# Product-key attention: projecting three tiles ahead, key transposes moved to PSUM bank 2, and row maxima and output adds moved to other points of the step

A Trainium2 kernel in raw Bass, reviewed for correctness before it was run.

## The reference

~~~python
import numpy as np
import jax
import jax.numpy as jnp
def _softmax(x, axis=-1):
    return jax.nn.softmax(x, axis=axis)
def _gelu(x):
    return jax.nn.gelu(x, approximate=True)
def _silu(x):
    return jax.nn.silu(x)
def _sigmoid(x):
    return jax.nn.sigmoid(x)
def _layernorm(x, axis=-1, eps=1e-05):
    m = jnp.mean(x, axis=axis, keepdims=True)
    v = jnp.var(x, axis=axis, keepdims=True)
    return (x - m) / jnp.sqrt(v + eps)
def _scatter_add(tgt, idx, src, axis=0):
    return tgt.at[idx].add(src)
def _segment_sum(src, seg, n):
    return jax.ops.segment_sum(src, seg, n)
kernel_name = 'mk_adj_ffn_d2_adj_r2_713ed9'
def setup_inputs(seed: int=0):
    np.random.seed(seed)
    _w = jnp.asarray
    def _rec_inputs():
        import jax
        import jax.numpy as jnp
        _gk = jax.random.key(seed)
        x = -0.0005207 + 1.001 * jax.random.normal(jax.random.fold_in(_gk, 1), (2048, 128), jnp.float32)
        _a = jax.random.bernoulli(jax.random.fold_in(_gk, 2), 0.00195312, (2048, 2048))
        _a = jnp.logical_or(_a, jnp.swapaxes(_a, -1, -2))
        _a = jnp.logical_or(_a, jnp.eye(2048, dtype=bool))
        adj = _a.astype(jnp.int32)
        return (x, adj)
    x, adj = _rec_inputs()
    def _L0_gnn_setup():
        import jax, jax.numpy as jnp
        import numpy as np
        MIN_NORM = 1e-15
        EPS = 1e-07
        MASK_FILL = -9000000000000000.0
        def logmap0(x, c):
            K = 1.0 / c
            sqrtK = K ** 0.5
            y = x[:, 1:]
            y_norm = jnp.clip(jnp.linalg.norm(y, axis=-1, keepdims=True), MIN_NORM)
            theta = jnp.clip(x[:, :1] / sqrtK, 1.0 + EPS)
            res = sqrtK * jnp.arccosh(theta) * y / y_norm
            return jnp.concatenate([jnp.zeros_like(x[:, :1]), res], axis=1)
        def proj(x, c):
            K = 1.0 / c
            y = x[:, 1:]
            x0 = jnp.sqrt(K + jnp.sum(y * y, axis=-1, keepdims=True))
            return jnp.concatenate([x0, y], axis=1)
        def expmap0(u, c):
            K = 1.0 / c
            sqrtK = K ** 0.5
            x = u[:, 1:]
            x_norm = jnp.clip(jnp.linalg.norm(x, axis=-1, keepdims=True), MIN_NORM)
            theta = x_norm / sqrtK
            res = jnp.concatenate([sqrtK * jnp.cosh(theta), sqrtK * jnp.sinh(theta) * x / x_norm], axis=1)
            return proj(res, c)
        key = jax.random.key(seed)
        k1, k2, k3, k4, k5 = jax.random.split(key, 5)
        N, D_in, D_out = (4096, 128, 128)
        x = jax.random.normal(k1, (N, D_in), dtype=jnp.float32)
        adj = jax.random.randint(k2, (N, N), 0, 2, dtype=jnp.int32)
        W_gcn = jax.random.normal(k3, (D_in - 1, D_out - 1), dtype=jnp.float32)
        std_w = 1.414 * (2.0 / (D_out + D_out)) ** 0.5
        W_att = jax.random.normal(k4, (D_out, D_out), dtype=jnp.float32) * std_w
        std_a = 1.414 * (2.0 / (2 * D_out + 1)) ** 0.5
        a_att = jax.random.normal(k5, (2 * D_out, 1), dtype=jnp.float32) * std_a
        return {'x': x, 'adj': adj, 'k': 1, 'W_gcn': W_gcn, 'W_att': W_att, 'a_att': a_att}
    _L0_gnn_all = _L0_gnn_setup()
    _L0_gnn_in = {k: v for k, v in _L0_gnn_all.items() if k in ('W_gcn', 'W_att', 'a_att')}
    del _L0_gnn_all
    def _L0_ffn_setup():
        import jax, jax.numpy as jnp
        import numpy as np
        EPS = 1e-08
        key = jax.random.key(seed)
        kx, kw, kb = jax.random.split(key, 3)
        B, S, K, N = (64, 2048, 128, 128)
        x = jax.random.normal(kx, (B, S, K), dtype=jnp.float32)
        bound_w = np.sqrt(6.0 / K) / np.sqrt(1.0 + 5.0)
        weight = jax.random.uniform(kw, (N, K), dtype=jnp.float32, minval=-bound_w, maxval=bound_w)
        bound_b = 1.0 / np.sqrt(K)
        bias = jax.random.uniform(kb, (N,), dtype=jnp.float32, minval=-bound_b, maxval=bound_b)
        return {'x': x, 'weight': weight, 'bias': bias}
    _L0_ffn_all = _L0_ffn_setup()
    _L0_ffn_in = {k: v for k, v in _L0_ffn_all.items() if k in ('weight', 'bias')}
    del _L0_ffn_all
    def _L1_gnn_setup():
        import jax, jax.numpy as jnp
        import numpy as np
        ALPHA = 0.2
        NEG_INF = -9000000000000000.0
        key = jax.random.key(seed)
        k1, k2, k3, k4 = jax.random.split(key, 4)
        N, F_in, F_out = (4096, 128, 128)
        x = jax.random.normal(k1, (N, F_in), dtype=jnp.float32)
        adj = jax.random.randint(k2, (N, N), 0, 2, dtype=jnp.int32)
        W = jax.random.normal(k3, (F_in, F_out), dtype=jnp.float32) * (1.0 / np.sqrt(F_in))
        a = jax.random.normal(k4, (2 * F_out, 1), dtype=jnp.float32) * 0.05
        return {'x': x, 'adj': adj, 'W': W, 'a': a}
    _L1_gnn_all = _L1_gnn_setup()
    _L1_gnn_in = {k: v for k, v in _L1_gnn_all.items() if k in ('W', 'a')}
    del _L1_gnn_all
    def _L1_ffn_setup():
        import jax, jax.numpy as jnp
        import numpy as np
        DIM = 128
        HEADS = 8
        NUM_KEYS = 128
        NUM_KV = NUM_KEYS ** 2
        PK_TOPK = 16
        FINAL_TOPK = 16
        DIM_KEY = DIM // 2
        P = 2
        def _pk(x, Wq_pk, pk_keys):
            b, n, _ = x.shape
            q = (x @ Wq_pk).reshape(b, n, P, HEADS, DIM_KEY).transpose(2, 0, 1, 3, 4)
            sim = jnp.einsum('pbnhd,pkhd->pbnhk', q, pk_keys)
            scores, idx = jax.lax.top_k(sim, PK_TOPK)
            idx0 = idx[0]
            idx1 = idx[1] * NUM_KEYS
            index = (idx0[..., :, None] + idx1[..., None, :]).reshape(b, n, HEADS, PK_TOPK * PK_TOPK)
            score = (scores[0][..., :, None] + scores[1][..., None, :]).reshape(b, n, HEADS, PK_TOPK * PK_TOPK)
            final_scores, pk_idx = jax.lax.top_k(score, FINAL_TOPK)
            final_indices = jnp.take_along_axis(index, pk_idx, axis=-1)
            final_scores = jax.nn.softmax(final_scores, axis=-1)
            return (final_scores, final_indices)
        key = jax.random.key(seed)
        ks = jax.random.split(key, 7)
        b, n = (2, 512)
        std = 0.02
        x = jax.random.normal(ks[0], (b, n, DIM), dtype=jnp.float32)
        Wq_pk = jax.random.normal(ks[1], (DIM, P * HEADS * DIM_KEY), dtype=jnp.float32) * std
        pk_keys = jax.random.normal(ks[2], (P, NUM_KEYS, HEADS, DIM_KEY), dtype=jnp.float32) * std
        Wq = jax.random.normal(ks[3], (DIM, HEADS * DIM), dtype=jnp.float32) * std
        keys_table = jax.random.normal(ks[4], (NUM_KV * HEADS, DIM), dtype=jnp.float32) * std
        values_table = jax.random.normal(ks[5], (NUM_KV * HEADS, DIM), dtype=jnp.float32) * std
        Wo = jax.random.normal(ks[6], (DIM * HEADS, DIM), dtype=jnp.float32) * std
        return {'x': x, 'Wq_pk': Wq_pk, 'pk_keys': pk_keys, 'Wq': Wq, 'keys_table': keys_table, 'values_table': values_table, 'Wo': Wo}
    _L1_ffn_all = _L1_ffn_setup()
    _L1_ffn_in = {k: v for k, v in _L1_ffn_all.items() if k in ('Wq_pk', 'pk_keys', 'Wq', 'keys_table', 'values_table', 'Wo')}
    del _L1_ffn_all
    return {'x': x, 'adj': adj, 'L0_gnn_W_gcn': _L0_gnn_in['W_gcn'], 'L0_gnn_W_att': _L0_gnn_in['W_att'], 'L0_gnn_a_att': _L0_gnn_in['a_att'], 'L0_ffn_weight': _L0_ffn_in['weight'], 'L0_ffn_bias': _L0_ffn_in['bias'], 'L1_gnn_W': _L1_gnn_in['W'], 'L1_gnn_a': _L1_gnn_in['a'], 'L1_ffn_Wq_pk': _L1_ffn_in['Wq_pk'], 'L1_ffn_pk_keys': _L1_ffn_in['pk_keys'], 'L1_ffn_Wq': _L1_ffn_in['Wq'], 'L1_ffn_keys_table': _L1_ffn_in['keys_table'], 'L1_ffn_values_table': _L1_ffn_in['values_table'], 'L1_ffn_Wo': _L1_ffn_in['Wo']}
def reference(x, adj, L0_gnn_W_gcn, L0_gnn_W_att, L0_gnn_a_att, L0_ffn_weight, L0_ffn_bias, L1_gnn_W, L1_gnn_a, L1_ffn_Wq_pk, L1_ffn_pk_keys, L1_ffn_Wq, L1_ffn_keys_table, L1_ffn_values_table, L1_ffn_Wo):
    import jax
    import jax.numpy as jnp
    def _L0_gnn_ref(x, adj, k, W_gcn, W_att, a_att):
        import jax, jax.numpy as jnp
        import numpy as np
        MIN_NORM = 1e-15
        EPS = 1e-07
        MASK_FILL = -9000000000000000.0
        def logmap0(x, c):
            K = 1.0 / c
            sqrtK = K ** 0.5
            y = x[:, 1:]
            y_norm = jnp.clip(jnp.linalg.norm(y, axis=-1, keepdims=True), MIN_NORM)
            theta = jnp.clip(x[:, :1] / sqrtK, 1.0 + EPS)
            res = sqrtK * jnp.arccosh(theta) * y / y_norm
            return jnp.concatenate([jnp.zeros_like(x[:, :1]), res], axis=1)
        def proj(x, c):
            K = 1.0 / c
            y = x[:, 1:]
            x0 = jnp.sqrt(K + jnp.sum(y * y, axis=-1, keepdims=True))
            return jnp.concatenate([x0, y], axis=1)
        def expmap0(u, c):
            K = 1.0 / c
            sqrtK = K ** 0.5
            x = u[:, 1:]
            x_norm = jnp.clip(jnp.linalg.norm(x, axis=-1, keepdims=True), MIN_NORM)
            theta = x_norm / sqrtK
            res = jnp.concatenate([sqrtK * jnp.cosh(theta), sqrtK * jnp.sinh(theta) * x / x_norm], axis=1)
            return proj(res, c)
        c = float(k)
        N = x.shape[0]
        logx = logmap0(x, c)
        Wx = logx[:, 1:] @ W_gcn
        tmp = jnp.concatenate([jnp.zeros((N, 1), x.dtype), Wx], axis=1)
        fun7 = proj(expmap0(tmp, c), c)
        h_in = logmap0(fun7, c)
        h = h_in @ W_att
        F_ = h.shape[1]
        e = h @ a_att[:F_] + (h @ a_att[F_:]).T
        att = jnp.where(adj > 0, e, MASK_FILL)
        att = jax.nn.softmax(att, axis=1)
        h_prime = att @ h
        emb = jax.nn.elu(h_prime)
        emb = proj(emb, c)
        out = expmap0(jax.nn.sigmoid(logmap0(emb, c)), c)
        return out
    def _L0_ffn_ref(x, weight, bias):
        import jax, jax.numpy as jnp
        import numpy as np
        EPS = 1e-08
        orig_shape = x.shape
        K = weight.shape[1]
        xf = x.reshape(-1, K)
        log_x = jnp.log(jnp.abs(xf) + EPS)
        x_sign = jnp.sign(xf)
        log_w = jnp.log(jnp.abs(weight) + EPS)
        w_sign = jnp.sign(weight)
        mx = jnp.max(log_x, axis=-1, keepdims=True)
        mw = jnp.max(log_w, axis=-1, keepdims=True)
        acc = jnp.einsum('mk,nk->mn', jnp.exp(log_x - mx), jnp.exp(log_w - mw))
        log_out = jnp.log(acc) + mx + mw.T
        out_sign = jnp.sign(jnp.einsum('mk,nk->mn', x_sign, w_sign))
        out = out_sign * jnp.exp(log_out) + bias
        return out.reshape(orig_shape[:-1] + (weight.shape[0],))
    def _L1_gnn_ref(x, adj, W, a):
        import jax, jax.numpy as jnp
        import numpy as np
        ALPHA = 0.2
        NEG_INF = -9000000000000000.0
        h = x @ W
        F_out = h.shape[1]
        a1 = a[:F_out, 0]
        a2 = a[F_out:, 0]
        s1 = h @ a1
        s2 = h @ a2
        e = jax.nn.leaky_relu(s1[:, None] + s2[None, :], negative_slope=ALPHA)
        scores = jnp.where(adj > 0, e, NEG_INF)
        attention = jax.nn.softmax(scores, axis=1)
        h_prime = attention @ h
        return jax.nn.elu(h_prime)
    def _L1_ffn_ref(x, Wq_pk, pk_keys, Wq, keys_table, values_table, Wo):
        import jax, jax.numpy as jnp
        import numpy as np
        DIM = 128
        HEADS = 8
        NUM_KEYS = 128
        NUM_KV = NUM_KEYS ** 2
        PK_TOPK = 16
        FINAL_TOPK = 16
        DIM_KEY = DIM // 2
        P = 2
        def _pk(x, Wq_pk, pk_keys):
            b, n, _ = x.shape
            q = (x @ Wq_pk).reshape(b, n, P, HEADS, DIM_KEY).transpose(2, 0, 1, 3, 4)
            sim = jnp.einsum('pbnhd,pkhd->pbnhk', q, pk_keys)
            scores, idx = jax.lax.top_k(sim, PK_TOPK)
            idx0 = idx[0]
            idx1 = idx[1] * NUM_KEYS
            index = (idx0[..., :, None] + idx1[..., None, :]).reshape(b, n, HEADS, PK_TOPK * PK_TOPK)
            score = (scores[0][..., :, None] + scores[1][..., None, :]).reshape(b, n, HEADS, PK_TOPK * PK_TOPK)
            final_scores, pk_idx = jax.lax.top_k(score, FINAL_TOPK)
            final_indices = jnp.take_along_axis(index, pk_idx, axis=-1)
            final_scores = jax.nn.softmax(final_scores, axis=-1)
            return (final_scores, final_indices)
        b, n, d = x.shape
        q = (x @ Wq).reshape(b, n, HEADS, DIM) * DIM ** (-0.5)
        kv_scores, indices = _pk(x, Wq_pk, pk_keys)
        offsets = jnp.arange(HEADS, dtype=indices.dtype) * NUM_KV
        ind = indices + offsets[None, None, :, None]
        k = jnp.einsum('bnhk,bnhkd->bnhd', kv_scores, keys_table[ind])
        v = jnp.einsum('bnhk,bnhkd->bnhd', kv_scores, values_table[ind])
        sim = jnp.einsum('bihd,bjhd->bhij', q, k)
        neg = -jnp.finfo(sim.dtype).max
        causal = jnp.tril(jnp.ones((n, n), dtype=bool))
        sim = jnp.where(causal, sim, neg)
        attn = jax.nn.softmax(sim, axis=-1)
        out = jnp.einsum('bhij,bjhd->bhid', attn, v)
        out = out.transpose(0, 2, 1, 3).reshape(b, n, HEADS * DIM)
        return out @ Wo
    x = x + _L0_gnn_ref(_layernorm(x, axis=-1), adj, 1, L0_gnn_W_gcn, L0_gnn_W_att, L0_gnn_a_att)
    x = x + _L0_ffn_ref(_layernorm(x, axis=-1)[None], L0_ffn_weight, L0_ffn_bias)[0]
    x = x + _L1_gnn_ref(_layernorm(x, axis=-1), adj, L1_gnn_W, L1_gnn_a)
    x = x + _L1_ffn_ref(_layernorm(x, axis=-1)[None], L1_ffn_Wq_pk, L1_ffn_pk_keys, L1_ffn_Wq, L1_ffn_keys_table, L1_ffn_values_table, L1_ffn_Wo)[0]
    return x
_drawn_inputs = setup_inputs
def setup_inputs(seed=0):
    import zlib
    import numpy as np
    out = dict(_drawn_inputs(seed))
    spreads = {}
    factors = {'L0_ffn_bias': 21.429,
     'L1_gnn_a': 64.0,
     'L1_ffn_Wq_pk': 41.873,
     'L1_ffn_pk_keys': 36.533,
     'L1_ffn_Wq': 64.0,
     'L1_ffn_keys_table': 64.0,
     'L1_ffn_values_table': 42.526,
     'L1_ffn_Wo': 38.18}
    for name, (base, spread) in spreads.items():
        noise = np.random.default_rng([zlib.crc32(name.encode()), seed]).standard_normal(out[name].shape)
        drawn = base * np.exp(spread * noise) if base else spread * noise
        out[name] = jnp.asarray(drawn.astype(out[name].dtype))
    for name, factor in factors.items():
        out[name] = (out[name] * factor).astype(out[name].dtype)
    return out
~~~

## The kernel before

This version passed the check below.

Parts that the change does not touch are left out, as marked.

~~~python
from contextlib import ExitStack
import concourse.bass as bass
from concourse import mybir
F32 = mybir.dt.float32
BF16 = mybir.dt.bfloat16
I32 = mybir.dt.int32
U32 = mybir.dt.uint32
ALU = mybir.AluOpType
ACT = mybir.ActivationFunctionType
X = mybir.AxisListType.X
P = 128
N = 2048
T = N // P
D = 128
G = 4
GT = T // G
GC = N // G
HEADS = 8
NKEY = 128
TOPK = 16
DK = D // 2
NKV = NKEY * NKEY
QSCALE = float(D) ** -0.5
LN_EPS = 1e-5
MASK_FILL = -9e15
CAUSAL_FILL = -1e30
LOWEST = -3.0e38
ARC_MIN = 1.0 + 1e-7
MIN_NORM = 1e-15
LNS_EPS = 1e-8
ALPHA = 0.2
RING = 4
STAIRS = [(0, 1, 16), (1, 1, 8), (2, 2, 5), (4, 4, 3), (8, 8, 1)]
NCAND = sum(n * w for _, n, w in STAIRS)
# ... lines 35 to 40 left out
def build(nc, x_d, adj_d, wg_d, watt_d, aatt_d, wffn_d, bffn_d, wgat_d, agat_d, wpkq_d, pkk_d, table_d, wo_d, out_d):
    with ExitStack() as ctx:
        def sb(name, shape, dt=F32):
            return ctx.enter_context(nc.sbuf_tensor(name, shape, dt))
        def sem(name):
            return ctx.enter_context(nc.semaphore(name))
        ps = ctx.enter_context(nc.psum_tensor("ps", [P, 8, 512], F32))
# ... lines 48 to 61 left out
        maskb = ring[:, :, :, :].rearrange("p r k c -> p (r k c)").bitcast(BF16).rearrange("p (t n) -> p t n", t=T)
        kv = work[:, 0:2 * N].rearrange("p (t c) -> p t c", t=T)
        kT = work[:, 2 * N:3 * N]
        prob = work[:, 3 * N:5 * N].rearrange("p (s n) -> p s n", s=2)
        ident = sb("ident", [P, P])
        causal = sb("causal", [P, P])
        ones = sb("ones", [P, P])
# ... lines 69 to 130 left out
        head_in, head_used, wo_in, wo_used = sem("head_in"), sem("head_used"), sem("wo_in"), sem("wo_used")
        qp_full, qp_sb, sim_full, sim_sb, bank0_free = sem("qp_full"), sem("qp_sb"), sem("sim_full"), sem("sim_sb"), sem("bank0_free")
        best_ready, wexp_ready, rows_full = sem("best_ready"), sem("wexp_ready"), sem("rows_full")
        gathered, slot_free = [sem(f"gathered{i}") for i in range(RING)], sem("slot_free")
        kv_full, kt_full, kt_sb = sem("kv_full"), sem("kt_full"), sem("kt_sb")
        s_full, nmax_full, prob_full = sem("s_full"), sem("nmax_full"), sem("prob_full")
        ot_full, ot_sb, proj_full, bank1_free = sem("ot_full"), sem("ot_sb"), sem("proj_full"), sem("bank1_free")
# ... lines 138 to 167 left out
        def _(pool):
            nc.gpsimd.memset(wg[:, :], 0.0).then_inc(wg_zero, 1)
            nc.gpsimd.memset(keyd[:, :], 0.0).then_inc(const_pool, 1)
            nc.gpsimd.memset(ident[:, :], 0.0).then_inc(const_pool, 1)
            nc.gpsimd.memset(causal[:, :], 0.0).then_inc(const_pool, 1)
            nc.gpsimd.memset(hoff[:, :], 0.0).then_inc(const_pool, 1)
            pool.wait_ge(const_pool, 4)
            nc.gpsimd.affine_select(out=ident[:, :], in_=ident[:, :], compare_op=ALU.not_equal, fill=1.0,
                                    base=0, pattern=[[-1, P]], channel_multiplier=1).then_inc(const_pool, 1)
            nc.gpsimd.affine_select(out=causal[:, :], in_=causal[:, :], compare_op=ALU.is_ge, fill=CAUSAL_FILL,
# ... lines 178 to 196 left out
        def _(dve):
            v = nc.vector
            c = Count()
            S = [sc[:, i, :] for i in range(24)]
# ... lines 201 to 431 left out
            def find_start(t):
                s = t % 2
                dve.wait_ge(sim_sb, 1)
                dve.sem_inc(sim_sb, -1)
                dve.sem_inc(bank0_free, 1)
                for p in range(2):
                    v.max(half[:, p, 0, 0:8], sim[:, s, p * NKEY:(p + 1) * NKEY]).then_inc(dve_done, c.one())
# ... lines 439 to 467 left out
                v.max_index(bpos[:, 0:8], best[:, t % 2, 0:8], cand[:, 0, :]).then_inc(dve_done, c.one())
                v.tensor_scalar(nbest[:, t % 2:t % 2 + 1], best[:, t % 2, 0:1], -1.0, None, ALU.mult).then_inc(dve_done, c.one())
            def find_best_second(t):
                v.max(best[:, t % 2, 8:16], candr[:, :]).then_inc(best_ready, 1)
            def find_best_index(t):
                v.max_index(bpos[:, 8:16], best[:, t % 2, 8:16], candr[:, :]).then_inc(dve_done, c.one())
            def look_up_1(t):
                v.tensor_copy(bposf[:, :], bpos[:, :]).then_inc(dve_done, c.one())
            def look_up_2(t):
                v.tensor_tensor(pick[:, :, :], bposf[:, :].unsqueeze(2).to_broadcast([P, TOPK, NCAND]),
                                     iota[:, :].unsqueeze(1).to_broadcast([P, TOPK, NCAND]), ALU.is_equal).then_inc(dve_done, c.one())
            def look_up_3(t):
                v.tensor_tensor(pick[:, :, :], pick[:, :, :],
                                     cand[:, 1, :].unsqueeze(1).to_broadcast([P, TOPK, NCAND]), ALU.mult).then_inc(dve_done, c.one())
            def look_up_4(t):
                v.tensor_reduce(rowf[:, :], pick[:, :, :], X, ALU.add).then_inc(dve_done, c.one())
            def look_up_5(t):
                v.tensor_copy(rows[:, t % RING, :], rowf[:, :]).then_inc(rows_full, 1)
            def weigh(t):
                dve.wait_ge(wexp_ready, 1)
                dve.sem_inc(wexp_ready, -1)
                v.reciprocal(wrec[:, t % 2:t % 2 + 1], wsum[:, t % 2:t % 2 + 1]).then_inc(dve_done, c.one())
                dve.wait_ge(dve_done, c.n)
                v.tensor_scalar(wgt[:, t % 4, :], wexp[:, t % 2, :], wrec[:, t % 2:t % 2 + 1], None, ALU.mult).then_inc(dve_done, c.one())
                dve.wait_ge(dve_done, c.n)
            def find_all(t):
                for f in (find_start, find_replace, find_second, find_index, find_rows, find_pairs, find_best,
                          find_best_replace):
                    f(t)
                    dve.wait_ge(dve_done, c.n)
                find_best_second(t)
                v.tensor_copy(bposf[:, 0:8], bpos[:, 0:8]).then_inc(dve_done, c.one())
                dve.wait_ge(dve_done, c.n)
                find_best_index(t)
                dve.wait_ge(dve_done, c.n)
                for f in (look_up_1, look_up_2, look_up_3, look_up_4):
                    f(t)
                    dve.wait_ge(dve_done, c.n)
                look_up_5(t)
            def sum_rows(t, k):
                row, w = ring[:, t % RING, k, :], wgt[:, t % 4, k:k + 1]
                a = acc[:, k % 2, :]
                if k < 2:
                    v.tensor_scalar(a, row, w, None, ALU.mult).then_inc(dve_done, c.one())
                else:
                    v.scalar_tensor_tensor(a, row, w, a, ALU.mult, ALU.add).then_inc(dve_done, c.one())
                return c.n
            def score_max(t):
                dve.wait_ge(s_full, 1)
                dve.sem_inc(s_full, -1)
                v.reduce_max(nmax[:, t % 2:t % 2 + 1],
                             ps[:, 4:8, :].rearrange("p b n -> p (b n)")[:, 0:(t + 1) * P], X,
                             negate=True).then_inc(nmax_full, 1)
            def add_out(t):
                dve.wait_ge(proj_full, 1)
                dve.sem_inc(proj_full, -1)
                v.reciprocal(prec[:, t % 4:t % 4 + 1], psum_row[:, t % 4:t % 4 + 1]).then_inc(dve_done, c.one())
                dve.wait_ge(dve_done, c.n)
                if t == T - 1:
                    dve.sem_inc(wo_used, 1)
                v.scalar_tensor_tensor(xs[:, t, :], ps[:, 1, P:2 * P], prec[:, t % 4:t % 4 + 1], xs[:, t, :],
                                       ALU.mult, ALU.add).then_inc(bank1_free, 1)
            def step(h, t, first, last):
                a = (t + 2) % T
                find = not (last and t >= T - 2)
                prev = not (first and t == 0)
                if not (last and t >= T - 1):
                    weigh((t + 1) % T)
                if t == T - 2 and find:
                    v.tensor_scalar(hoff[:, :], hoff[:, :], float(NKV), None, ALU.add).then_inc(dve_done, c.one())
                if find:
                    find_start(a)
                if prev:
                    score_max((t - 1) % T)
                dve.wait_ge(dve_done, c.n)
                if find:
                    find_replace(a)
                dve.wait_ge(gathered[t % RING], h * (16 * TOPK * (T // RING)) + 16 * TOPK * (t // RING + 1))
                sum_rows(t, 0)
                n1 = sum_rows(t, 1)
                dve.wait_ge(dve_done, n1 - 2)
                if find:
                    find_second(a)
                dve.wait_ge(dve_done, n1 - 1)
                n2 = sum_rows(t, 2)
                dve.wait_ge(dve_done, n1)
                n3 = sum_rows(t, 3)
                if find:
                    dve.wait_ge(dve_done, n2 - 1)
                    find_index(a)
                dve.wait_ge(dve_done, n2)
                n4 = sum_rows(t, 4)
                dve.wait_ge(dve_done, n3)
                n5 = sum_rows(t, 5)
                if find:
                    dve.wait_ge(dve_done, n4 - 1)
                    find_rows(a)
                dve.wait_ge(dve_done, n4)
                n6 = sum_rows(t, 6)
                dve.wait_ge(dve_done, n5)
                n7 = sum_rows(t, 7)
                if find:
                    dve.wait_ge(dve_done, n6 - 1)
                    find_pairs(a)
                dve.wait_ge(dve_done, n6)
                n8 = sum_rows(t, 8)
                dve.wait_ge(dve_done, n7)
                n9 = sum_rows(t, 9)
                if find:
                    dve.wait_ge(dve_done, n8 - 1)
                    find_best(a)
                dve.wait_ge(dve_done, n8)
                n10 = sum_rows(t, 10)
                if find:
                    dve.wait_ge(dve_done, n10 - 1)
                    find_best_replace(a)
                dve.wait_ge(dve_done, n9)
                n11 = sum_rows(t, 11)
                if find:
                    dve.wait_ge(dve_done, n11 - 1)
                    find_best_second(a)
                dve.wait_ge(dve_done, n10)
                n12 = sum_rows(t, 12)
                if find:
                    dve.wait_ge(dve_done, n12)
                    find_best_index(a)
                dve.wait_ge(dve_done, n11)
                n13 = sum_rows(t, 13)
                if find:
                    dve.wait_ge(dve_done, n13 - 1)
                    look_up_1(a)
                dve.wait_ge(dve_done, n12)
                n14 = sum_rows(t, 14)
                if find:
                    dve.wait_ge(dve_done, n14 - 1)
                    look_up_2(a)
                dve.wait_ge(dve_done, n13)
                n15 = sum_rows(t, 15)
                if find:
                    dve.wait_ge(dve_done, n15 - 1)
                    look_up_3(a)
                    dve.wait_ge(dve_done, c.n)
                    look_up_4(a)
                    dve.wait_ge(dve_done, c.n)
                    look_up_5(a)
                dve.wait_ge(dve_done, c.n)
                dve.sem_inc(slot_free, 1)
                if prev:
                    add_out((t - 1) % T)
                v.tensor_tensor(kv[:, t, :], acc[:, 0, :], acc[:, 1, :], ALU.add).then_inc(kv_full, 1)
                if last and t == T - 1:
                    dve.sem_inc(out_ready, 1)
            dve.sem_inc(slot_free, RING)
            dve.sem_inc(bank1_free, 1)
            find_all(0)
            weigh(0)
            find_all(1)
            dve.wait_ge(dve_done, c.n)
            dve.sem_inc(dve_done, -c.n)
            c.n = 0
            for t in range(T):
                step(0, t, True, False)
            dve.wait_ge(dve_done, c.n)
            dve.sem_inc(dve_done, -c.n)
            c.n = 0
            with dve.Fori(1, HEADS - 1) as h:
                for t in range(T):
                    step(h, t, False, False)
                dve.wait_ge(dve_done, c.n)
                dve.sem_inc(dve_done, -c.n)
                c.n = 0
            for t in range(T):
                step(HEADS - 1, t, False, True)
            score_max(T - 1)
            dve.wait_ge(proj_full, 1)
            dve.sem_inc(proj_full, -1)
            v.reciprocal(prec[:, 3:4], psum_row[:, 3:4]).then_inc(dve_done, c.one())
            dve.wait_ge(dve_done, c.n)
            v.scalar_tensor_tensor(xs[:, T - 1, :], ps[:, 1, P:2 * P], prec[:, 3:4], xs[:, T - 1, :],
                                   ALU.mult, ALU.add).then_inc(out_ready, 1)
        @block.scalar
        def _(act):
            s = nc.scalar
            S = [sc[:, i, :] for i in range(24)]
            act.wait_ge(wg_zero, 1)
            act.dma_start(wg[1:D, 1:D], wg_d).then_inc(in_wg, 16)
            act.dma_start(watt[:, :], watt_d).then_inc(in_w, 16)
            act.dma_start(wgat[:, :], wgat_d).then_inc(in_w, 16)
            act.dma_start(avec[:, 0, :], aatt_d).then_inc(in_w, 16)
            act.dma_start(avec[:, 1, :], agat_d).then_inc(in_w, 16)
            act.dma_start(wffn[:, :], wffn_d).then_inc(in_w, 16)
            act.dma_start(bffn[0:64, :], bffn_d.partition_broadcast(64)).then_inc(in_w, 16)
            act.dma_start(bffn[64:P, :], bffn_d.partition_broadcast(64)).then_inc(in_w, 16)
            def answer(out, in_, func, scale=1.0):
                act.wait_ge(to_act, 1)
                act.sem_inc(to_act, -1)
                s.activation(out, in_, func, scale=scale).then_inc(from_act, 1)
            def turned(reader):
                for g in range(G):
                    act.wait_ge(tr_full, 1)
                    act.sem_inc(tr_full, -1)
                    s.activation(aT[:, g * GC:(g + 1) * GC], ps[:, g, :], ACT.Copy).then_inc(reader, 1)
            answer(S[1], S[0], ACT.Sqrt)
            answer(sc[:, 7:9, :], sc[:, 3:5, :], ACT.Sqrt)
            answer(S[12], S[9], ACT.Ln)
            turned(tr_sb)
            answer(S[4], S[3], ACT.Sqrt)
            act.wait_ge(to_act, 1)
            act.sem_inc(to_act, -1)
            s.activation(S[6], S[5], ACT.Exp)
            s.activation(S[7], S[5], ACT.Exp, scale=-1.0).then_inc(from_act, 1)
            answer(S[15], S[14], ACT.Sqrt)
            answer(S[20], S[19], ACT.Sqrt)
            answer(S[0], S[21], ACT.Ln)
            turned(tr_sb)
            act.wait_ge(in_w, 16 * 7)
            s.activation(wsgn[:, :], wffn[:, :], ACT.Sign).then_inc(sign_ok, 1)
            def prepare():
                for g in range(G):
                    act.wait_ge(hT_full, 1)
                    act.sem_inc(hT_full, -1)
                    s.activation(hT[:, g * GC:(g + 1) * GC], ps[:, g, :], ACT.Copy).then_inc(hT_sb, 1)
            def attend(layer):
                def turned_probs():
                    act.wait_ge(pt_full, 1)
                    act.sem_inc(pt_full, -1)
                    s.activation(pts[:, self_parity[0] % 2, :], ps[:, 2 + self_parity[0] % 2, :],
                                 ACT.Copy).then_inc(pt_sb, 1)
                    self_parity[0] += 1
                self_parity = [0]
                def probs(t):
                    row = prow[:, t % 3, :]
                    act.wait_ge(t_ready, 1)
                    act.sem_inc(t_ready, -1)
                    if layer == 1:
                        s.activation(row, row, ACT.Identity, bias=s1[:, t:t + 1]).then_inc(v_ready, 1)
                        act.wait_ge(lr_ready, 1)
                        act.sem_inc(lr_ready, -1)
                    s.activation(row, row, ACT.Exp, bias=nb[:, t:t + 1],
                                 accum_out=rsum[:, t:t + 1]).then_inc(p_ready, 1)
                probs(0)
                for t in range(T):
                    for b in range(T // 4):
                        if b == 2 and t + 1 < T:
                            probs(t + 1)
                        turned_probs()
            prepare()
            attend(0)
            answer(xnf, xnf, ACT.Exp)
            answer(sc[:, 5:7, :], sc[:, 3:5, :], ACT.Sqrt)
            answer(S[12], S[9], ACT.Sqrt)
            answer(S[14], S[13], ACT.Ln)
            answer(xn[:, :, 1:D], xn[:, :, 1:D], ACT.Tanh, scale=0.5)
            answer(S[4], S[3], ACT.Sqrt)
            act.wait_ge(to_act, 1)
            act.sem_inc(to_act, -1)
            s.activation(S[6], S[5], ACT.Exp)
            s.activation(S[7], S[5], ACT.Exp, scale=-1.0).then_inc(from_act, 1)
            answer(S[15], S[14], ACT.Sqrt)
            answer(S[1], S[0], ACT.Sqrt)
            turned(xT_sb)
            for g in range(G):
                act.wait_ge(abs_ready, 1)
                act.sem_inc(abs_ready, -1)
                s.activation(sgT[:, g * GC:(g + 1) * GC], aT[:, g * GC:(g + 1) * GC], ACT.Sign).then_inc(sgn_ready, 1)
            for g in range(G):
                act.wait_ge(sgn_full, 1)
                act.sem_inc(sgn_full, -1)
                s.activation(uf[:, g * GC:(g + 1) * GC], ps[:, 4 + g, :], ACT.Sign).then_inc(sgn_sb, 1)
            answer(S[1], S[0], ACT.Sqrt)
            turned(tr_sb)
            prepare()
            attend(1)
            answer(xnf, xnf, ACT.Exp)
            answer(S[1], S[0], ACT.Sqrt)
            turned(tr_sb)
            def project_out(t):
                act.wait_ge(qp_full, 1)
                act.sem_inc(qp_full, -1)
                s.activation(qpk[:, :], ps[:, 0, 0:P], ACT.Copy)
                s.activation(qT[:, t % 4, :], ps[:, 0, P:2 * P], ACT.Copy, scale=QSCALE).then_inc(qp_sb, 1)
                act.wait_ge(sim_full, 1)
                act.sem_inc(sim_full, -1)
                if t == T - 1:
                    act.sem_inc(head_used, 1)
                s.activation(sim[:, t % 2, :], ps[:, 0, 2 * P:4 * P], ACT.Copy).then_inc(sim_sb, 1)
            def exp_best(t):
                act.wait_ge(best_ready, 1)
                act.sem_inc(best_ready, -1)
                s.activation(wexp[:, t % 2, :], best[:, t % 2, :], ACT.Exp, bias=nbest[:, t % 2:t % 2 + 1],
                             accum_out=wsum[:, t % 2:t % 2 + 1]).then_inc(wexp_ready, 1)
            def softmax(t):
                act.wait_ge(nmax_full, 1)
                act.sem_inc(nmax_full, -1)
                L = (t + 1) * P
                s.activation(prob[:, t % 2, 0:L], ps[:, 4:8, :].rearrange("p b n -> p (b n)")[:, 0:L], ACT.Exp,
                             bias=nmax[:, t % 2:t % 2 + 1], accum_out=psum_row[:, t % 4:t % 4 + 1]).then_inc(prob_full, 1)
            def turned_out(t, parity):
                for b in range(t // 4 + 1):
                    n = min(4, t + 1 - 4 * b)
                    act.wait_ge(pt_full, 1)
                    act.sem_inc(pt_full, -1)
                    s.activation(pts[:, (parity + b) % 2, 0:n * P], ps[:, 2 + (parity + b) % 2, 0:n * P],
                                 ACT.Copy).then_inc(pt_sb, 1)
                act.wait_ge(ot_full, 1)
                act.sem_inc(ot_full, -1)
                s.activation(oT[:, :], ps[:, 1, 0:P], ACT.Copy).then_inc(ot_sb, 1)
            def key_out(t):
                act.wait_ge(kt_full, 1)
                act.sem_inc(kt_full, -1)
                s.activation(kT[:, t * P:(t + 1) * P], ps[:, 0, 0:P], ACT.Copy).then_inc(kt_sb, 1)
            def step(t, first, last):
                find = not (last and t >= T - 2)
                if find:
                    project_out((t + 2) % T)
                if not (first and t == 0):
                    softmax((t - 1) % T)
                    turned_out((t - 1) % T, PARITY[(t - 1) % T])
                if find:
                    exp_best((t + 2) % T)
                key_out(t)
            project_out(0)
            exp_best(0)
            project_out(1)
            exp_best(1)
            for t in range(T):
                step(t, True, False)
            with act.Fori(1, HEADS - 1):
                for t in range(T):
                    step(t, False, False)
            for t in range(T):
                step(t, False, True)
            softmax(T - 1)
            turned_out(T - 1, PARITY[T - 1])
        @block.tensor
        def _(pe):
            m = nc.tensor
            def turn(rows_sem):
                pe.wait_ge(rows_sem, 1)
                pe.sem_inc(rows_sem, -1)
                for g in range(G):
                    for i in range(GT):
                        ins = m.transpose(ps[:, g, i * P:(i + 1) * P], xn[:, g * GT + i, :], ident[:, :])
                    ins.then_inc(tr_full, 1)
            pe.wait_ge(const_ok, 1)
            turn(rows_ready)
            pe.wait_ge(in_wg, 16)
            for g in range(G):
                pe.wait_ge(tr_sb, 1)
                pe.sem_inc(tr_sb, -1)
                for i in range(GT):
                    t = g * GT + i
                    ins = m.matmul(ps[:, 4 + g, i * P:(i + 1) * P], aT[:, t * P:(t + 1) * P], wg[:, :],
                                   start=True, stop=True)
                ins.then_inc(mm_full, 1)
            turn(rows_ready)
            def prepare(w, layer):
                for g in range(G):
                    pe.wait_ge(tr_sb, 1)
                    pe.sem_inc(tr_sb, -1)
                    m.matmul(ps[:, g, :], w[:, :], aT[:, g * GC:(g + 1) * GC], start=True, stop=True).then_inc(hT_full, 1)
                for g in range(G):
                    for i in range(GT):
                        t = g * GT + i
                        ins = m.matmul(ps[:, 4 + g, i * P:(i + 1) * P], aT[:, t * P:(t + 1) * P], w[:, :],
                                       start=True, stop=True)
                    ins.then_inc(h_full, 1)
                pe.wait_ge(h_sb, 1)
                pe.sem_inc(h_sb, -1)
                pe.wait_ge(hT_sb, G)
                pe.sem_inc(hT_sb, -G)
                for t in range(T):
                    ins = m.matmul(ps[:, 4, t:t + 1], hT[:, t * P:(t + 1) * P], avec[:, layer, 0:1], start=True, stop=True)
                ins.then_inc(s_full1, 1)
                for g in range(G):
                    m.matmul(ps[:, g, :], a2b[:, layer, :], hT[:, g * GC:(g + 1) * GC], start=True, stop=True).then_inc(s2_full, 1)
                pe.wait_ge(h_sb, G - 1)
                pe.sem_inc(h_sb, -(G - 1))
                pe.wait_ge(s2_sb, 1)
                pe.sem_inc(s2_sb, -1)
            def attend():
                blocks = [(t, b) for t in range(T) for b in range(T // 4)]
                def turn_probs(n):
                    t, b = blocks[n]
                    if b == 0:
                        pe.wait_ge(p_ready, 1)
                        pe.sem_inc(p_ready, -1)
                    for i in range(4):
                        j = 4 * b + i
                        ins = m.transpose(ps[:, 2 + n % 2, i * P:(i + 1) * P], prow[:, t % 3, j * P:(j + 1) * P], ident[:, :])
                    ins.then_inc(pt_full, 1)
                def sum_probs(n):
                    t, b = blocks[n]
                    if b == 0 and t >= 2:
                        pe.wait_ge(hp_free, 1)
                        pe.sem_inc(hp_free, -1)
                    pe.wait_ge(pt_sb, 1)
                    pe.sem_inc(pt_sb, -1)
                    for i in range(4):
                        j = 4 * b + i
                        ins = m.matmul(ps[:, t % 2, 0:D], pts[:, n % 2, i * P:(i + 1) * P], hB[:, j, :],
                                       start=(j == 0), stop=(j == T - 1))
                        if b == T // 4 - 1 and i == 0:
                            ins.then_inc(p_used, 1)
                    if b == T // 4 - 1:
                        ins.then_inc(hp_full, 1)
                turn_probs(0)
                for n in range(len(blocks)):
                    if n + 1 < len(blocks):
                        turn_probs(n + 1)
                    sum_probs(n)
                pe.wait_ge(hp_free, 2)
                pe.sem_inc(hp_free, -2)
            pe.wait_ge(in_w, 16 * 7)
            pe.wait_ge(prep_sb, 1)
            pe.sem_inc(prep_sb, -1)
            prepare(watt, 0)
            attend()
            turn(rows_ready)
            pe.wait_ge(sign_ok, 1)
            for g in range(G):
                pe.wait_ge(sgn_ready, 1)
                pe.sem_inc(sgn_ready, -1)
                for i in range(GT):
                    t = g * GT + i
                    m.matmul(ps[:, g, i * P:(i + 1) * P], hT[:, t * P:(t + 1) * P], wabs[:, :], start=True, stop=True)
                for i in range(GT):
                    t = g * GT + i
                    ins = m.matmul(ps[:, 4 + g, i * P:(i + 1) * P], sgT[:, t * P:(t + 1) * P], wsgn[:, :],
                                   start=True, stop=True)
                ins.then_inc(sgn_full, 1)
            turn(rows_ready)
            prepare(wgat, 1)
            attend()
            turn(rows_ready)
            pe.wait_ge(tr_sb, G)
            pe.sem_inc(tr_sb, -G)
            def project(t):
                if t == 0:
                    pe.wait_ge(head_in, 48)
                    pe.sem_inc(head_in, -48)
                cols = aT[:, t * P:(t + 1) * P]
                m.matmul(ps[:, 0, 0:P], wpkq[:, 0:D], cols, start=True, stop=True)
                m.matmul(ps[:, 0, P:2 * P], wpkq[:, D:2 * D], cols, start=True, stop=True).then_inc(qp_full, 1)
                pe.wait_ge(qp_sb, 1)
                pe.sem_inc(qp_sb, -1)
                m.matmul(ps[:, 0, 2 * P:4 * P], qpk[:, :], keyd[:, :], start=True, stop=True).then_inc(sim_full, 1)
                pe.wait_ge(bank0_free, 1)
                pe.sem_inc(bank0_free, -1)
            def turn_keys(t):
                pe.wait_ge(kv_full, 1)
                pe.sem_inc(kv_full, -1)
                m.transpose(ps[:, 0, 0:P], kv[:, t, 0:D], ident[:, :]).then_inc(kt_full, 1)
            def scores(t):
                pe.wait_ge(kt_sb, 1)
                pe.sem_inc(kt_sb, -1)
                for at in range(0, t * P, 512):
                    w = min(512, t * P - at)
                    m.matmul(ps[:, 4 + at // 512, 0:w], qT[:, t % 4, :], kT[:, at:at + w], start=True, stop=True)
                own = ps[:, 4 + t // 4, t * P % 512:t * P % 512 + P]
                m.matmul(own, ident[:, :], causal[:, :], start=True, stop=False)
                m.matmul(own, qT[:, t % 4, :], kT[:, t * P:(t + 1) * P], start=False, stop=True).then_inc(s_full, 1)
            def values(t, parity):
                pe.wait_ge(prob_full, 1)
                pe.sem_inc(prob_full, -1)
                last = t // 4
                def turn_probs(b):
                    for j in range(4 * b, min(4 * b + 4, t + 1)):
                        ins = m.transpose(ps[:, 2 + (parity + b) % 2, j % 4 * P:(j % 4 + 1) * P],
                                          prob[:, t % 2, j * P:(j + 1) * P], ident[:, :])
                    ins.then_inc(pt_full, 1)
                turn_probs(0)
                pe.wait_ge(bank1_free, 1)
                pe.sem_inc(bank1_free, -1)
                for b in range(last + 1):
                    if b < last:
                        turn_probs(b + 1)
                    pe.wait_ge(pt_sb, 1)
                    pe.sem_inc(pt_sb, -1)
                    for j in range(4 * b, min(4 * b + 4, t + 1)):
                        ins = m.matmul(ps[:, 1, 0:P], kv[:, j, D:2 * D], pts[:, (parity + b) % 2, j % 4 * P:(j % 4 + 1) * P],
                                       start=(j == 0), stop=(j == t))
                ins.then_inc(ot_full, 1)
                if t == 0:
                    pe.wait_ge(wo_in, 16)
                    pe.sem_inc(wo_in, -16)
                pe.wait_ge(ot_sb, 1)
                pe.sem_inc(ot_sb, -1)
                m.matmul(ps[:, 1, P:2 * P], oT[:, :], wo[:, :], start=True, stop=True).then_inc(proj_full, 1)
            def step(t, first, last):
                if not (last and t >= T - 2):
                    project((t + 2) % T)
                if not (first and t == 0):
                    values((t - 1) % T, PARITY[(t - 1) % T])
                turn_keys(t)
                scores(t)
            project(0)
            project(1)
            for t in range(T):
                step(t, True, False)
            with pe.Fori(1, HEADS - 1):
                for t in range(T):
                    step(t, False, False)
            for t in range(T):
                step(t, False, True)
            values(T - 1, PARITY[T - 1])
PARITY = [sum(s // 4 + 1 for s in range(t)) % 2 for t in range(T)]
def kernel(x, adj, L0_gnn_W_gcn, L0_gnn_W_att, L0_gnn_a_att, L0_ffn_weight, L0_ffn_bias, L1_gnn_W, L1_gnn_a,
           L1_ffn_Wq_pk, L1_ffn_pk_keys, L1_ffn_Wq, L1_ffn_keys_table, L1_ffn_values_table, L1_ffn_Wo):
    import numpy as np
    import concourse.bacc as bacc
    from concourse.bass_utils import run_bass_kernel_spmd
    wpk = np.asarray(L1_ffn_Wq_pk).reshape(D, 2, HEADS, DK).transpose(2, 0, 1, 3).reshape(HEADS, D, 2 * DK)
    wq = np.asarray(L1_ffn_Wq).reshape(D, HEADS, D).transpose(1, 0, 2)
    arrays = {
        "x_in": np.asarray(x),
        "adj_in": np.asarray(adj),
        "w_gcn": np.asarray(L0_gnn_W_gcn),
        "w_att": np.asarray(L0_gnn_W_att),
        "a_att": np.asarray(L0_gnn_a_att).reshape(2, D).T,
        "w_ffn_t": np.asarray(L0_ffn_weight).T,
        "b_ffn": np.asarray(L0_ffn_bias),
        "w_gat": np.asarray(L1_gnn_W),
        "a_gat": np.asarray(L1_gnn_a).reshape(2, D).T,
        "w_pkq": np.concatenate([wpk, wq], axis=2),
        "pk_keys": np.asarray(L1_ffn_pk_keys).transpose(2, 0, 3, 1).reshape(HEADS, 2 * DK, NKEY),
        "table": np.concatenate([np.asarray(L1_ffn_keys_table), np.asarray(L1_ffn_values_table)], axis=1),
        "w_o": np.asarray(L1_ffn_Wo).reshape(HEADS, D, D),
    }
    arrays = {n: np.ascontiguousarray(a) for n, a in arrays.items()}
    nc = bacc.Bacc("TRN2", target_bir_lowering=False, num_devices=1)
    args = [nc.dram_tensor(n, a.shape, mybir.dt.from_np(a.dtype), kind="ExternalInput").ap() for n, a in arrays.items()]
    args.append(nc.dram_tensor("out", (N, D), F32, kind="ExternalOutput").ap())
    build(nc, *args)
    r = run_bass_kernel_spmd(nc, [arrays], core_ids=[0])
    return r.results[0]["out"]
~~~

## The change

The change takes stalls out of the per-tile loop of the last layer. PE and ACT now run `values(t - 1)` first and project tile `t + 3` instead of `t + 2`, so the similarity scores are waiting when DVE starts its top-k search. Key transposes move from bank 0 to bank 2, and `bank0_free` becomes a credit taken before each projection. DVE delays `score_max` into the row sums and delays `add_out` by about one step, so that it no longer waits at once for PE and ACT.

~~~diff
--- before.py
+++ after.py
@@ -536,10 +536,10 @@
                 if t == T - 2 and find:
                     v.tensor_scalar(hoff[:, :], hoff[:, :], float(NKV), None, ALU.add).then_inc(dve_done, c.one())
                 if find:
                     find_start(a)
-                if prev:
-                    score_max((t - 1) % T)
+                if t >= 2:
+                    add_out(t - 2)
                 dve.wait_ge(dve_done, c.n)
                 if find:
                     find_replace(a)
                 dve.wait_ge(gathered[t % RING], h * (16 * TOPK * (T // RING)) + 16 * TOPK * (t // RING + 1))
@@ -551,15 +551,19 @@
                 dve.wait_ge(dve_done, n1 - 1)
                 n2 = sum_rows(t, 2)
                 dve.wait_ge(dve_done, n1)
                 n3 = sum_rows(t, 3)
+                if prev and (t - 1) % T < 8:
+                    score_max((t - 1) % T)
                 if find:
                     dve.wait_ge(dve_done, n2 - 1)
                     find_index(a)
                 dve.wait_ge(dve_done, n2)
                 n4 = sum_rows(t, 4)
                 dve.wait_ge(dve_done, n3)
                 n5 = sum_rows(t, 5)
+                if prev and (t - 1) % T >= 8:
+                    score_max((t - 1) % T)
                 if find:
                     dve.wait_ge(dve_done, n4 - 1)
                     find_rows(a)
                 dve.wait_ge(dve_done, n4)
@@ -611,14 +615,15 @@
                     dve.wait_ge(dve_done, c.n)
                     look_up_5(a)
                 dve.wait_ge(dve_done, c.n)
                 dve.sem_inc(slot_free, 1)
-                if prev:
-                    add_out((t - 1) % T)
+                if prev and t == 0:
+                    add_out(T - 1)
                 v.tensor_tensor(kv[:, t, :], acc[:, 0, :], acc[:, 1, :], ALU.add).then_inc(kv_full, 1)
                 if last and t == T - 1:
                     dve.sem_inc(out_ready, 1)
             dve.sem_inc(slot_free, RING)
+            dve.sem_inc(bank0_free, 1)
             dve.sem_inc(bank1_free, 1)
             find_all(0)
             weigh(0)
             find_all(1)
@@ -637,8 +642,9 @@
                 dve.sem_inc(dve_done, -c.n)
                 c.n = 0
             for t in range(T):
                 step(HEADS - 1, t, False, True)
+            add_out(T - 2)
             score_max(T - 1)
             dve.wait_ge(proj_full, 1)
             dve.sem_inc(proj_full, -1)
             v.reciprocal(prec[:, 3:4], psum_row[:, 3:4]).then_inc(dve_done, c.one())
@@ -774,22 +780,22 @@
                 s.activation(oT[:, :], ps[:, 1, 0:P], ACT.Copy).then_inc(ot_sb, 1)
             def key_out(t):
                 act.wait_ge(kt_full, 1)
                 act.sem_inc(kt_full, -1)
-                s.activation(kT[:, t * P:(t + 1) * P], ps[:, 0, 0:P], ACT.Copy).then_inc(kt_sb, 1)
+                s.activation(kT[:, t * P:(t + 1) * P], ps[:, 2, 0:P], ACT.Copy).then_inc(kt_sb, 1)
             def step(t, first, last):
-                find = not (last and t >= T - 2)
-                if find:
-                    project_out((t + 2) % T)
                 if not (first and t == 0):
                     softmax((t - 1) % T)
                     turned_out((t - 1) % T, PARITY[(t - 1) % T])
-                if find:
+                if not (last and t >= T - 3):
+                    project_out((t + 3) % T)
+                if not (last and t >= T - 2):
                     exp_best((t + 2) % T)
                 key_out(t)
             project_out(0)
+            project_out(1)
             exp_best(0)
-            project_out(1)
+            project_out(2)
             exp_best(1)
             for t in range(T):
                 step(t, True, False)
             with act.Fori(1, HEADS - 1):
@@ -905,20 +911,20 @@
             def project(t):
                 if t == 0:
                     pe.wait_ge(head_in, 48)
                     pe.sem_inc(head_in, -48)
+                pe.wait_ge(bank0_free, 1)
+                pe.sem_inc(bank0_free, -1)
                 cols = aT[:, t * P:(t + 1) * P]
                 m.matmul(ps[:, 0, 0:P], wpkq[:, 0:D], cols, start=True, stop=True)
                 m.matmul(ps[:, 0, P:2 * P], wpkq[:, D:2 * D], cols, start=True, stop=True).then_inc(qp_full, 1)
                 pe.wait_ge(qp_sb, 1)
                 pe.sem_inc(qp_sb, -1)
                 m.matmul(ps[:, 0, 2 * P:4 * P], qpk[:, :], keyd[:, :], start=True, stop=True).then_inc(sim_full, 1)
-                pe.wait_ge(bank0_free, 1)
-                pe.sem_inc(bank0_free, -1)
             def turn_keys(t):
                 pe.wait_ge(kv_full, 1)
                 pe.sem_inc(kv_full, -1)
-                m.transpose(ps[:, 0, 0:P], kv[:, t, 0:D], ident[:, :]).then_inc(kt_full, 1)
+                m.transpose(ps[:, 2, 0:P], kv[:, t, 0:D], ident[:, :]).then_inc(kt_full, 1)
             def scores(t):
                 pe.wait_ge(kt_sb, 1)
                 pe.sem_inc(kt_sb, -1)
                 for at in range(0, t * P, 512):
@@ -954,16 +960,17 @@
                 pe.wait_ge(ot_sb, 1)
                 pe.sem_inc(ot_sb, -1)
                 m.matmul(ps[:, 1, P:2 * P], oT[:, :], wo[:, :], start=True, stop=True).then_inc(proj_full, 1)
             def step(t, first, last):
-                if not (last and t >= T - 2):
-                    project((t + 2) % T)
                 if not (first and t == 0):
                     values((t - 1) % T, PARITY[(t - 1) % T])
+                if not (last and t >= T - 3):
+                    project((t + 3) % T)
                 turn_keys(t)
                 scores(t)
             project(0)
             project(1)
+            project(2)
             for t in range(T):
                 step(t, True, False)
             with pe.Fori(1, HEADS - 1):
                 for t in range(T):
~~~

## The check

The check is the build for the chip, then a run in the instruction-level simulator with its race detector on. The run must end, and the outputs must be finite and agree with the reference within bounds. The ways it can end:

A. it passes
B. a data race: two accesses to the same memory (SBUF, PSUM or DRAM) that nothing orders, a PSUM bank conflict among them
C. a semaphore race: a wait that different increments can meet, or an increment or clear that is not ordered with a wait and can change what the wait sees
D. deadlock or hang: instructions wait on each other for ever, whether the build finds the cycle, the simulator stops, or the run times out
E. NaN or inf turns up in an output or on the way
F. wrong values: finite, but they differ from the reference by more than the check allows
G. a read of memory that was never written or still holds another tile's data, or an access out of bounds
H. the build refuses the kernel: no space, an operand or instruction that the hardware rules do not allow, or a check of the builder such as low-precision accumulation
I. the chip stops the program with an error

## The review, before the run

**Bank 0 and `sim`: safe.** The credits are one initial increment plus one per `find_start`. `project(t+3)` therefore takes the credit of `find_start(t+2)`, which follows `sim_sb` and so ACT's copy out of bank 0. `project_out(t+3)` writes `sim[(t+1)%2]`. Its last readers ran in DVE step t-1 and were drained by `dve.wait_ge(dve_done, c.n)` before `slot_free`. One credit is left at the end, which is harmless.

**`qT`, four slots: safe.** Slot `(t+3)%4` was last read by `scores(t-1)`. ACT passes `softmax(t-1)` before it writes the slot.

**Bank 2: safe.** `values(t-1)` takes every `pt_sb` before `turn_keys(t)` writes. `scores(t)` takes `kt_sb` before the next `turn_probs`.

**Banks 4 to 7, `prob`, `nmax`, `kT`: safe.** The chain `s_full`, `nmax_full`, `prob_full` still orders them. `kv_full` cannot double up, because `score_max(t)` in step t+1 waits for `scores(t)`. `score_max` does not touch `dve_done`, so the literal counts n1 to n15 still hold.

**`head_in`/`head_used`: safe.** Projection of tile 15 moves to step 12 and tile 0 of the next head to step 13. The load is still ordered by `head_used`.

**Head 0 startup: safe.** `project(1)` and `project(2)` take the credits of `find_start(0)` and `find_start(1)`. The new ACT order meets them without a cycle.

**`add_out`, `proj_full`, `bank1_free`: not closed.** Listing the calls per head:
- `if t >= 2: add_out(t - 2)` gives tiles 0 to 13.
- `if prev and t == 0: add_out(T - 1)` gives tile 15 of the previous head.
- Tile 14 appears only in the single `add_out(T - 2)` after the last head.

Heads 0 to 6 never call `add_out(14)`. PE still raises `proj_full` 16 times per head.

Numbers at head 1, step 0:
- `bank1_free` has received 1 + 14 = 15 increments, and `values(0..14)` took all 15.
- `values(15)` must wait for a sixteenth.
- DVE reaches `add_out(T - 1)` and finds `proj_full` = 1, left by `values(14)`. It goes ahead on the wrong tile's completion.

That wait was the only thing ordering several accesses:
- `v.reciprocal(prec..., psum_row[:, t % 4...])` reads `psum_row[:, 3]`. ACT's `softmax(15)` writes it through `accum_out`. After `score_max(15)`, DVE has no wait that covers this write.
- DVE then writes `kv[:, 0, :]` for head 1. The increment just given to `bank1_free` lets PE's `values(15)` read `kv[:, 0, D:2 * D]` of head 0. Nothing orders the two.
- `dve.sem_inc(wo_used, 1)` releases the reload of `wo` before `values(15)` has multiplied by it.
- `xs[:, 15, :]` receives tile 14's projection scaled by tile 15's reciprocal.

**Later consequence.** In head 1 step 1, `values(0)` needs 17 increments and 16 exist. The next comes from `add_out` in DVE step 2, behind `weigh(3)` and `find_start(4)`. Those need `exp_best(3)` and `project_out(4)` in ACT step 1. Both now sit behind `turned_out(0)`, which waits for `ot_full` from the stuck `values(0)`. That is a closed cycle, one or two steps after the unordered accesses.

**Second doubt.** In the last head `sem_inc(out_ready, 1)` now comes before `add_out(T - 2)`. If the store released by it covers tile 14, that is another unordered pair. The store code is not shown.

**Shapes, dtypes, build.** The changed operands keep their shapes and dtypes. Bank 2 takes the same 128-column transpose output that bank 0 took. Nothing new is read unwritten.

**Least trust:** the head boundary of `add_out`, where tile T-2 of every head but the last has no call. The unordered reads and writes at head 1 step 0 come before the deadlock, so a detector that reports during the run meets them first. One that reports only after the run would show the hang instead.

Chances: A 2%, B 64%, C 3%, D 27%, E 0%, F 3%, G 1%, H 0%, I 0%.

Forecast: B

## The result

The version failed with a data race.

~~~text
RaceCondition: Single-core race (core 0)
READ(psum_row) without proper synchronization with prior op WRITE(psum_row) which is Activation instruction #401, but this READ is only synchronized with Activation instructions through #400.
Prior Instruction I-7730 : ACT Activation out=[dt.float32@work_set+8192:[[10240, 128], [1, 2048]], dt.float32@psum_row_set+3:[[4, 128], [1, 1]]] in=[dt.float32@ps_set+2048:[[4096, 128], [1, 2048]], dt.float32@nmax_set+1:[[2, 128], [1, 1]], 1, 0] func=ActivationFunctionType.Exp  update:S[prob_full]++1
Current Instruction I-3766 : DVE Reciprocal out=[dt.float32@prec_set+3:[[4, 128], [1, 1]]] in=[dt.float32@psum_row_set+3:[[4, 128], [1, 1]]]  update:S[dve_done]++1
~~~

## The repair

A later version passed the same check. Against the failing version:

~~~diff
--- before.py
+++ after.py
@@ -531,20 +531,20 @@
                 a = (t + 2) % T
                 find = not (last and t >= T - 2)
                 prev = not (first and t == 0)
                 if not (last and t >= T - 1):
                     weigh((t + 1) % T)
                 if t == T - 2 and find:
                     v.tensor_scalar(hoff[:, :], hoff[:, :], float(NKV), None, ALU.add).then_inc(dve_done, c.one())
                 if find:
                     find_start(a)
-                if t >= 2:
-                    add_out(t - 2)
+                if prev and t != 1:
+                    add_out((t - 2) % T)
                 dve.wait_ge(dve_done, c.n)
                 if find:
                     find_replace(a)
                 dve.wait_ge(gathered[t % RING], h * (16 * TOPK * (T // RING)) + 16 * TOPK * (t // RING + 1))
                 sum_rows(t, 0)
                 n1 = sum_rows(t, 1)
                 dve.wait_ge(dve_done, n1 - 2)
                 if find:
                     find_second(a)
~~~

## Why

**The fault.** The change replaces one `add_out` call per step by three sites:

- `if t >= 2:` with `add_out(t - 2)` covers tiles 0 to 13 of a head.
- `if prev and t == 0:` with `add_out(T - 1)` covers tile 15 of the previous head.
- `add_out(T - 2)` after the last head covers tile 14, once.

Tile 14 of heads 0 to 6 has no call. PE still runs `values` for all 16 tiles of each head, so from head 1 on `proj_full` no longer pairs an `add_out` with its own tile.

**The counts.** When DVE reaches `add_out(T - 1)` in head 1, step 0, it has run `add_out` 14 times. `bank1_free` has received 1 + 14 = 15 increments, and `values(0)` to `values(14)` use all 15. `values(15)` therefore cannot pass `pe.wait_ge(bank1_free, 1)`. `proj_full` gets 15 increments against 14 taken, so DVE's `dve.wait_ge(proj_full, 1)` is met by tile 14.

**The message.** The writer has 2048 columns, destination `work_set+8192` (`prob` slot 1) and accumulator `psum_row_set+3`. Those are the operands of `softmax(15)`. The reader is a reciprocal from `psum_row_set+3` to `prec_set+3`.

DVE's furthest link to ACT before it is `score_max(15)`; the `proj_full` it takes afterwards, from `values(14)`, reaches back no further than `turned_out(14)`. `score_max(15)` waits on `s_full`, which PE raises in `scores(15)` after taking `kt_sb` from `key_out(15)`. The next activation in ACT's code is `softmax(15)`. This fits "only synchronized with Activation instructions through #400" against a writer numbered 401. A `proj_full` from `values(15)` would have supplied the missing order, because `values(15)` waits for `prob_full`.

The message names no head. Head 1, step 0 follows from the count: the first `softmax(15)` runs there in ACT's code, and by the deadlock below DVE runs no later `add_out` on slot 3.

**What would follow (not run).**
- `xs[:, T - 1, :]` receives tile 14's projection, since `values(15)` has not written its own.
- The early `bank1_free` lets `values(15)` read `kv[:, 0, D:2 * D]` while DVE overwrites `kv[:, 0, :]`.
- `values(0)` of head 1 then needs a 17th `bank1_free`, and 16 exist. The 17th comes from `add_out(0)` in DVE step 2, which stands after `weigh(3)`. `weigh(3)` needs `exp_best(3)`, which in ACT step 1 stands after `turned_out(0)`. That waits for the `ot_full` of `values(0)`. PE waits for DVE, DVE for ACT and ACT for PE.

**The repair.** `if prev and t != 1:` with `add_out((t - 2) % T)` adds one call: at t = 0 of every head but the first it handles tile 14 of the head before. For t of 2 and above nothing changes. The call takes tile 14's `proj_full` and gives the sixteenth `bank1_free`, so the later `add_out(T - 1)` must wait for `values(15)`.

Over the run PE needs 8 × 16 = 128 credits of `bank1_free`. The failing code supplies 1 + 112 + 7 + 1 = 121. The repaired code supplies 1 + 112 + 7 + 8 = 128. `proj_full` is taken 121 and 128 times, against 128 raised. The repair is a cure: it restores the missing tile as well as the order.

The moves of `score_max`, the `bank0_free` credit, the three-tile projection lead and the key transpose in bank 2 are untouched by the repair. They stood in the version that passed, so they are not the fault. The closing `add_out(T - 2)` also stays, and it is needed for the last head.

**Not settled.** The run stopped at the first race. The wrong tile 15 and the deadlock rest on the counts alone.

## On a chip

By the code it would do harm on a chip: at head 1 tile 15 takes tile 14's projection whatever the timing, and the semaphore counts then close a deadlock within the next two steps. The skill page "Trainium Architecture — The Big Picture" says that engines run in parallel and are ordered only by semaphores, so the unordered accesses to `psum_row` and `kv` are real hazards too. No chip run is shown.

## The review in hindsight

The review was right. The deciding step was listing which tile each `add_out` site covers, which left "Heads 0 to 6 never call `add_out(14)`". It then put numbers on head 1, step 0: fifteen `bank1_free` increments all taken, and one stale `proj_full` left by `values(14)`. It named the very pair the tool reported, the reciprocal on `psum_row[:, 3]` against the accumulator of `softmax(15)`. It put that pair ahead of the deadlock in order of events, and this decided B over D.

One small imprecision: "Both now sit behind `turned_out(0)`" suggests that `exp_best` moved. It already stood after `turned_out` in the earlier version; only `project_out` changed sides. The cycle it describes still holds by the code.

Its second doubt, about `out_ready` coming before the final `add_out(T - 2)`, was stated conditionally. The repair leaves those lines as they were and passes, so that order was not a fault the check saw.

## What to carry to other kernels

When a call per tile is delayed across a loop boundary, list the tile indices that each new call site covers, for the first, a middle and the last trip of the outer loop. Then total the increments and takes of every semaphore the call touches; here 121 against 128 shows the missing calls at once. A counting semaphore does not say which tile it stands for: one skipped take lets the next wait pass on the previous tile's completion. A short count can thus appear as a data race before it appears as a hang.
